# A change to a kernel

A Trainium2 kernel in raw Bass. Each change is traced through the code before it is run; then its result is given, and at the end why.

## The inputs

From the reference program:

~~~python
kernel_name = 'mk_seq_postln_d2_jaxref_r8_5b15f9'
~~~

The reference program's inputs, by name, type and shape:

~~~text
L0_attn_x: float32 [1, 1024, 512]
L0_attn_w_attn: float32 [1536, 512]
L0_attn_w_proj: float32 [512, 512]
L0_attn_adapter_wte: float32 [10, 512]
L0_attn_gating: float32 [1]
L0_ffn_Wq: float32 [64, 512]
L0_ffn_Wr: float32 [48, 64]
L0_ffn_aux_keys: float32 [128, 64]
L0_ffn_aux_values: float32 [128, 512]
L0_ffn_Wvd: float32 [32, 512]
L0_ffn_Wvu: float32 [512, 32]
L0_ffn_Wu1: float32 [128, 512]
L0_ffn_bu1: float32 [128]
L0_ffn_Wu2: float32 [1, 128]
L0_ffn_bu2: float32 [1]
L0_ffn_gate_w1: float32 []
L0_ffn_gate_bias: float32 []
L0_ffn_log_rel: float32 [128]
L1_attn_Wq: float32 [512, 512]
L1_attn_Wk: float32 [512, 128]
L1_attn_Wv: float32 [512, 128]
L1_attn_Wo: float32 [512, 512]
L1_ffn_gate_w: float32 [1376, 512]
L1_ffn_up_w: float32 [1376, 512]
L1_ffn_down_w: float32 [512, 1376]
L1_ffn_gate_scale: float32 []
L1_ffn_up_scale: float32 []
L1_ffn_down_scale: float32 []
~~~

## The kernel

This version passes the check below. Parts that the changes do not touch are left out, as marked.

~~~python
from contextlib import ExitStack
import numpy as np
import concourse.bass as bass
from concourse import mybir
F32 = mybir.dt.float32
BF16 = mybir.dt.bfloat16
ALU = mybir.AluOpType
ACT = mybir.ActivationFunctionType
AX = mybir.AxisListType.X
P = 128
T, C = 1024, 512
H, D = 32, 16
NT = T // P
KC = C // P
CH = T // 512
R = 4
NG = H // R
KV1 = 8
NPART = 3
PAIRS = [(0, 0), (1, 0), (2, 0), (0, 1), (1, 1), (0, 2)]
KS = len(PAIRS) * D
KM = KS + NPART
VW = 32
ADP = 10
HPT = P // D
BOT, RDIM, NSLOT, VB, HU = 64, 48, 128, 32, 128
INTER = 1376
NI = -(-INTER // P)
# ... lines 29 to 36 stand in the diff
    assert offset % 4 == 0 and (n * size) % 4 == 0
    ap = arena[0:parts, offset // 4:offset // 4 + n * size // 4]
    if dtype != F32:
        ap = ap.bitcast(dtype)
    if len(dims) > 1:
        names = "abcd"[:len(dims)]
        ap = ap.rearrange(f"p ({' '.join(names)}) -> p {' '.join(names)}",
                          **{k: int(v) for k, v in zip(names, dims)})
    return ap
class Chain:
    def __init__(self, engine, semaphore):
        self.engine, self.semaphore, self.count = engine, semaphore, 0
    def __call__(self, instruction):
        self.count += 1
        instruction.then_inc(self.semaphore, 1)
        self.engine.wait_ge(self.semaphore, self.count)
def build(nc, d, out):
    with ExitStack() as stack:
        def sb(name, shape, dtype=F32):
            return stack.enter_context(nc.sbuf_tensor(name, shape, dtype))
        x_tok = sb("x_tok", [P, NT, C])
        xT = sb("xT", [P, KC, T])
        v_tok = sb("v_tok", [P, NT, C])
        ident = sb("ident", [P, P])
        ident_b = sb("ident_b", [P, P], BF16)
        maskb = sb("maskb", [P, P], BF16)
        arena_o = sb("arena_o", [P, 8192])
        arena_s = sb("arena_s", [P, 12288])
        arena_p = sb("arena_p", [P, 4096])
        v_grp = sb("v_grp", [P, 2, NT, R, VW])
        arena_w = sb("arena_w", [P, 6144])
        arena_f = sb("arena_f", [P, 4096])
        small = sb("small", [P, 2600])
        psum = stack.enter_context(nc.psum_tensor("psum", [P, 8, 512], F32))
        q_parts = [nc.dram_tensor(f"q_parts{n}", [H, NPART, D, T], BF16, kind="Internal").ap()
                   for n in range(2)]
        k_parts = [nc.dram_tensor(f"k_parts{n}", [h, NPART, D, T], BF16, kind="Internal").ap()
                   for n, h in ((0, H), (1, KV1))]
        wq_b = view(small, 0, [KC, BOT])
        wr_b = view(small, 1024, [RDIM], parts=BOT)
        akey_b = view(small, 1216, [NSLOT], parts=BOT)
        av_b = view(small, 1728, [KC, NSLOT])
        wvd_b = view(small, 3776, [KC, VB])
        wvu_b = view(small, 4288, [C], parts=VB)
        wu1_b = view(small, 6336, [KC, HU])
        wu2_b = view(small, 8384, [1])
        bu1_b = view(small, 8388, [1])
        logrel_b = view(small, 8392, [NSLOT])
        scal = view(small, 8904, [7])
        bu2, gate_w1, gate_bias, gating, s_gate, s_up, s_down = (scal[:, n:n + 1] for n in range(7))
        ones = view(small, 8932, [P])
        eps = view(small, 9444, [1])
        load_and_project(nc, d, 0, dict(
            x_tok=x_tok, xT=xT, v_tok=v_tok, arena_o=arena_o, arena_p=arena_p, arena_w=arena_w,
            arena_f=arena_f, ident=ident, ident_b=ident_b, maskb=maskb, psum=psum, v_grp=v_grp,
            arena_s=arena_s, q_parts=q_parts[0], k_parts=k_parts[0], ones=ones, eps=eps,
            small_loads=[
# ... lines 94 to 96 left out
                *[(scal[:, n:n + 1], d[k]) for n, k in enumerate(
# ... lines 98 to 100 left out
        attention(nc, 0, arena_o, arena_s, arena_p, v_tok, v_grp, ident_b, maskb,
                  q_parts[0], k_parts[0], psum)
        finish_attention(nc, 0, d, x_tok, xT, v_tok, arena_o, arena_s, arena_w,
# ... lines 104 to 107 left out
        load_and_project(nc, d, 1, dict(
            x_tok=x_tok, xT=xT, v_tok=v_tok, arena_o=arena_o, arena_p=arena_p, arena_w=arena_w,
            arena_f=arena_f, ident=ident, ident_b=ident_b, maskb=maskb, psum=psum, v_grp=v_grp,
            arena_s=arena_s, q_parts=q_parts[1], k_parts=k_parts[1], ones=ones, eps=eps, small_loads=[]))
        attention(nc, 1, arena_o, arena_s, arena_p, v_tok, v_grp, ident_b, maskb,
                  q_parts[1], k_parts[1], psum)
        finish_attention(nc, 1, d, x_tok, xT, v_tok, arena_o, arena_s, arena_w,
                         view(arena_w, 12288, [KC, C]), ident, eps, psum)
        swiglu(nc, d, x_tok, xT, arena_o, arena_s, arena_f, s_gate, s_up, s_down, eps, psum, out)
class Phase:
# ... lines 118 to 122 left out
    def sem(self, name):
        self.sems.append(self.nc.alloc_semaphore(f"{self.name}_{name}"))
        return self.sems[-1]
    def block(self):
        return self.stack.enter_context(self.nc.Block())
    def __exit__(self, *what):
        self.stack.__exit__(*what)
        if self.recycle and what[0] is None:
            self.nc.clear_and_free_semaphores(self.sems)
            self.nc.all_engine_barrier()
def load_and_project(nc, d, layer, m):
    nk = 4 if layer == 0 else 1
    n_out = C + nk * P + (C if layer == 0 else P)
    vw = C if layer == 0 else P
    w = view(m["arena_w"], 0, [KC, n_out])
    cos = view(m["arena_p"], 0, [T])
    sin = view(m["arena_p"], 4096, [T])
    parts = view(m["arena_p"], 8192, [2, NPART, 512], BF16)
    rot = view(m["arena_p"], 8192 + 6144, [P])
    q_rot = view(m["arena_o"], 0, [KC, T])
# ... lines 143 to 146 left out
    psum, xT, v_tok = m["psum"], m["xT"], m["v_tok"]
    units = [("q", t, c) for t in range(KC) for c in range(CH)] \
        + [("k", t, c) for t in range(nk) for c in range(CH)]
# ... lines 150 to 153 left out
    with Phase(nc, f"proj{layer}") as ph:
# ... lines 155 to 163 left out
        def _(sp):
            n_loads = 0
            if layer == 0:
                for k in range(KC):
                    sp.dma_start(xT[:, k, :], d["xT"][P * k:P * k + P, :]).then_inc(loaded, 16)
                    sp.dma_start(w[:, k, :], d["w0"][P * k:P * k + P, :]).then_inc(loaded, 16)
                    n_loads += 2
            sp.dma_start(rot, d["rot"]).then_inc(tables, 16)
            sp.dma_start(cos, d[f"cos{layer}"]).then_inc(tables, 16)
            sp.dma_start(sin, d[f"sin{layer}"]).then_inc(tables, 16)
            if layer == 0:
                n_aux = 0
                for dst, src in ((m["ident"][:, :], d["ident"]),
                                 (view(m["arena_f"], 0, [KC, C]), d["wo0"].rearrange("(k p) n -> p k n", p=P)),
                                 *m["small_loads"]):
                    if len(dst.shape) == 3 and len(src.shape) == 2:
                        src = src.rearrange("p (k n) -> p k n", k=KC)
                    sp.dma_start(dst, src).then_inc(aux_loaded, 16)
                    n_aux += 1
            for n, (kind, t, c) in enumerate(units):
                sp.wait_ge(lo_ready, n + 1)
                dest = m["q_parts"] if kind == "q" else m["k_parts"]
                for j in range(NPART):
                    sp.dma_start(dest[HPT * t:HPT * t + HPT, j, :, 512 * c:512 * c + 512],
                                 parts[:, n % 2, j, :]).then_inc(stored[n % 2], 16)
            for side in range(2):
                sp.wait_ge(stored[side], 16 * NPART * (n_units // 2))
            if layer == 0:
                sp.wait_ge(aux_loaded, 16 * n_aux)
        @block.tensor
        def _(pe):
            if layer == 0:
# ... lines 196 to 204 left out
            for n, (kind, t, c) in enumerate(units):
                if n >= 2:
                    pe.wait_ge(raw_ready, n - 1)
                col = (0 if kind == "q" else C) + P * t
                for k in range(KC):
                    last = pe.matmul(psum[:, n % 2, :], w[:, k, col:col + P],
# ... lines 211 to 223 left out
        def _(act):
            def high(n):
                act.wait_ge(sum_ready, n + 1)
                if n >= 2:
                    act.wait_ge(stored[n % 2], 16 * NPART * (n // 2))
                act.copy(parts[:, n % 2, 0, :], rotated(n)).then_inc(hi_ready, 1)
            for n in range(n_units):
# ... lines 231 to 234 left out
                act.copy(raw[:, n % 2, :], psum[:, n % 2, :]).then_inc(raw_ready, 1)
# ... lines 236 to 238 left out
            for t in range(NT):
                act.wait_ge(v_ready, t + 1)
                act.copy(v_tok[:, t, 0:vw], psum[:, 4 + t % 2, 0:vw]).then_inc(v_copied, 1)
        @block.vector
        def _(dve):
# ... lines 244 to 250 left out
            for n, (kind, t, c) in enumerate(units):
# ... lines 252 to 260 left out
        def _(pool):
            if layer == 0:
                pool.memset(m["v_grp"][:, :, :, :, D:VW], 1.0).then_inc(consts, 1)
                pool.memset(m["ones"], 1.0).then_inc(consts, 1)
                pool.memset(m["eps"], EPS).then_inc(consts, 1)
                pool.memset(m["maskb"][:, :], 0.0).then_inc(consts, 1)
                pool.memset(m["ident_b"][:, :], 0.0).then_inc(consts, 1)
                pool.wait_ge(consts, 5)
                pool.affine_select(out=m["maskb"][:, :], in_=m["maskb"][:, :], compare_op=ALU.is_ge,
                                   fill=-BIG, base=0, pattern=[[-1, P]], channel_multiplier=1)\
                    .then_inc(consts, 1)
                pool.affine_select(out=m["ident_b"][:, :], in_=m["ident_b"][:, :],
                                   compare_op=ALU.not_equal, fill=1.0, base=0, pattern=[[-1, P]],
# ... lines 274 to 276 left out
            for n, (kind, t, c) in enumerate(units):
# ... lines 278 to 293 left out
def adapter(nc, d, y_ad, arena_o, arena_w, arena_f, ident, gating, psum):
    q_rot = view(arena_o, 0, [KC, T])
    w = view(arena_w, 0, [KC, 3 * C])
    AW = HPT * ADP
    HT = NT // 2
# ... lines 299 to 303 left out
    mx = view(arena_f, 12864, [HT, H])
# ... lines 305 to 307 left out
    def heads(a):
        return a.rearrange("p t (h a) -> p t h a", a=ADP)
    with Phase(nc, "adapter") as ph:
        loaded, chain_s = ph.sem("loaded"), ph.sem("chain")
        kv_ready, bd_ready = ph.sem("kv_ready"), ph.sem("bd_ready")
        scores_ready, shifted, exped, prob_ready = (ph.sem(n) for n in
                                                    ("scores_ready", "shifted", "exped", "prob_ready"))
# ... lines 315 to 318 left out
        def _(sp):
            sp.dma_start(a_rep, d["a_repT"].rearrange("(k p) n -> p k n", p=P)).then_inc(loaded, 16)
            sp.dma_start(hm_k, d["hm_k"]).then_inc(loaded, 16)
            sp.dma_start(hm_v, d["hm_v"]).then_inc(loaded, 16)
            sp.wait_ge(loaded, 48)
        @block.tensor
        def _(pe):
# ... lines 326 to 335 left out
            for half in range(2):
# ... lines 337 to 343 left out
                last.then_inc(scores_ready, 1)
# ... lines 345 to 361 left out
        def _(act):
            for half in range(2):
# ... lines 364 to 367 left out
                for i in range(HT):
                    n = HT * half + i
                    act.wait_ge(pT_ready, n + 1)
                    if n >= 2:
                        act.wait_ge(y_ready, n - 1)
                    act.copy(pT[:, n % 2, :, :], psum[0:AW, 4 + n % 2, :].rearrange(
                        "p (t q) -> p t q", q=P)).then_inc(pT_copied, 1)
                    act.wait_ge(y_ready, n + 1)
                    act.copy(y_ad[:, n, :], psum[:, 6 + n % 2, :]).then_inc(y_copied, 1)
        @block.vector
        def _(dve):
            link = Chain(dve, chain_s)
            dve.wait_ge(kv_ready, 1)
            dve.wait_ge(loaded, 48)
            link(dve.tensor_tensor(
                ak_bd.rearrange("p t (h a) -> p t h a", a=ADP),
                psum[:, 6, 0:KC * ADP].rearrange("p (t o a) -> p t o a", o=1, a=ADP)
                .broadcast_to([P, KC, HPT, ADP]),
                hm_k.rearrange("p (t h a) -> p t h a", t=1, a=1).broadcast_to([P, KC, HPT, ADP]),
                ALU.mult))
            dve.tensor_tensor(
                av_bd.rearrange("p t (h f) -> p t h f", f=D),
                psum[0:AW, 7, :].rearrange("p (t h f) -> p t h f", h=HPT, f=D),
                hm_v.rearrange("p (t h f) -> p t h f", t=1, f=1).broadcast_to([AW, KC, HPT, D]),
                ALU.mult).then_inc(bd_ready, 1)
            for half in range(2):
                dve.wait_ge(scores_ready, half + 1)
                if half:
                    dve.wait_ge(exped, 1)
                ps = heads(psum[:, 0:HT, 0:H * ADP])
                wide = [P, HT, H, ADP]
                link(dve.tensor_reduce(mx, ps, AX, ALU.max))
                dve.tensor_tensor(heads(sc), ps, mx.rearrange("p t (h o) -> p t h o", o=1)
                                  .broadcast_to(wide), ALU.subtract).then_inc(shifted, 1)
                dve.wait_ge(exped, half + 1)
                dve.wait_ge(shifted, half + 1)
                link(dve.tensor_reduce(mx, heads(prob), AX, ALU.add))
                link(dve.reciprocal(mx, mx))
                link(dve.tensor_scalar(mx, mx, gating, None, ALU.mult))
                dve.tensor_tensor(heads(prob), heads(prob), mx.rearrange("p t (h o) -> p t h o", o=1)
                                  .broadcast_to(wide), ALU.mult).then_inc(prob_ready, 1)
def attention(nc, layer, arena_o, arena_s, arena_p, v_tok, v_grp, ident_b, maskb,
              q_parts, k_parts, psum):
    kr = R if layer == 0 else 1
    scale = float(D) ** -0.5
    q_st = view(arena_s, 0, [2, CH, R * 512], BF16)
    k_max = view(arena_s, 16384, [2, R * T], BF16)
    k_exp = view(arena_s, 32768, [2, R * T], BF16)
    pr = view(arena_p, 0, [NP_RING, 2, 512])
    o_raw = view(arena_o, 0, [NG, T])
    with Phase(nc, f"att{layer}", recycle=layer == 0) as ph, ExitStack() as own:
        mx = own.enter_context(nc.sbuf_tensor(f"mx{layer}", [P, CH, R * 4], F32))
        md = own.enter_context(nc.sbuf_tensor(f"md{layer}", [P, R * 4], F32))
        mst = own.enter_context(nc.sbuf_tensor(f"mst{layer}", [P, 2, NPART, R * 4], BF16))
        mT = own.enter_context(nc.sbuf_tensor(f"mT{layer}", [NPART * R * 4, 2, P], BF16))
        q_loaded = [[ph.sem(f"q_loaded{s}{c}") for c in range(CH)] for s in range(2)]
        max_loaded = [[ph.sem(f"max_loaded{s}{c}") for c in range(CH)] for s in range(2)]
# ... lines 425 to 455 stand in the diff
        def _(sp):
            def load_q(g, s, c):
                for j0, n in ((0, 3), (3, 2), (5, 1)):
                    sp.dma_start(
                        q_st[D * j0:D * (j0 + n), s, c, :].rearrange("p (h t) -> p h t", h=R),
                        q_parts[bass.ds(R * g, R), 0:n, :, 512 * c:512 * c + 512]
                        .rearrange("h j d t -> j d h t")).then_inc(q_loaded[s][c], 16)
            def load_k(g, s, dst, sem):
                for j, (_, kp) in enumerate(PAIRS):
                    sp.dma_start(
# ... lines 466 to 677 stand in the diff
            pool.memset(k_exp[KS:KM, 0, :], -1.0).then_inc(rows, 1)
# ... lines 679 to 703 stand in the diff
                                               channel_multiplier=-1).then_inc(masked, 1)
                        if c == 0 and not (last and a == 1):
                            load_v(g + 1, 1 - a)
            pairs(pool, body)
def norm_stats(dve, link, src, stats):
    link(dve.bn_stats(stats[:, 0:6], src))
    return dve.bn_aggr(stats[:, 6:8], stats[:, 0:6])
def norm_root(act, stats, eps):
    return act.activation(stats[:, 8:9], stats[:, 7:8], ACT.Sqrt, bias=eps)
def norm_apply(dve, link, dst, src, stats):
    link(dve.reciprocal(stats[:, 8:9], stats[:, 8:9]))
    return dve.tensor_scalar(dst, src, stats[:, 6:7], stats[:, 8:9], ALU.subtract, ALU.mult)
def finish_attention(nc, layer, d, x_tok, xT, v_tok, arena_o, arena_s, arena_w, w_out, ident, eps, psum):
    o_raw = view(arena_o, 0, [NG, T])
    y = view(arena_s, 0, [2, C])
    yT = view(arena_s, 4096, [2, KC, P])
    h = view(arena_s, 8192, [2, C])
    rec = view(arena_s, 12288, [H])
    stats = view(arena_s, 12416, [2, 9])
    with Phase(nc, f"fin{layer}") as ph:
        x_loaded, chain_s = ph.sem("x_loaded"), ph.sem("chain")
        oT_ready, y_ready, yT_ready, yT_copied = (ph.sem(n) for n in
                                                  ("oT_ready", "y_ready", "yT_ready", "yT_copied"))
        z_ready, x_ready, xT_ready, xT_copied = (ph.sem(n) for n in
                                                 ("z_ready", "x_ready", "xT_ready", "xT_copied"))
        z_added, var_ready, dev_ready = ph.sem("z_added"), ph.sem("var_ready"), ph.sem("dev_ready")
        block = ph.block()
        @block.sync
        def _(sp):
            if layer == 0:
                sp.dma_start(v_tok[:, :, :], d["x"].rearrange("(t p) c -> p t c", p=P))\
                    .then_inc(x_loaded, 16)
                w_next = view(arena_w, 0, [KC, C + 2 * P])
                sp.dma_start(w_next, d["w1"].rearrange("(k p) n -> p k n", p=P)).then_inc(x_loaded, 16)
                sp.dma_start(view(arena_w, 12288, [KC, C]), d["wo1"].rearrange("(k p) n -> p k n", p=P))\
                    .then_inc(x_loaded, 16)
                sp.wait_ge(x_loaded, 48)
        @block.tensor
        def _(pe):
            for s in range(NT + 4):
                if s < NT:
                    t = s
                    if t >= 2:
                        pe.wait_ge(y_ready, t - 1)
                    for g in range(NG):
                        last = pe.transpose(psum[:, 2 * (t % 2) + g // 4, P * (g % 4):P * (g % 4) + P],
                                            o_raw[:, g, P * t:P * t + P], ident[:, :])
                    last.then_inc(oT_ready, 1)
                if 0 <= s - 1 < NT:
                    t = s - 1
                    pe.wait_ge(y_ready, t + 1)
                    if t >= 1:
                        pe.wait_ge(yT_copied, t)
                    for k in range(KC):
                        last = pe.transpose(psum[:, 4, P * k:P * k + P],
# ... lines 759 to 779 left out
        def _(act):
            for s in range(NT + 4):
                if 0 <= s - 1 < NT:
# ... lines 783 to 786 left out
                    act.copy(yT[:, t % 2, :, :], psum[:, 4, :].rearrange("p (k q) -> p k q", q=P))\
# ... lines 788 to 792 left out
                if 0 <= s - 4 < NT:
                    t = s - 4
                    act.wait_ge(xT_ready, t + 1)
                    act.copy(xT[:, :, P * t:P * t + P], psum[:, 6, :].rearrange("p (k q) -> p k q", q=P))\
                        .then_inc(xT_copied, 1)
        @block.vector
        def _(dve):
            link = Chain(dve, chain_s)
            if layer == 0:
                dve.wait_ge(x_loaded, 48)
            for s in range(NT + 3):
                if s < NT:
# ... lines 805 to 811 left out
                    link(dve.reciprocal(rec, o[:, :, D]))
                    out_y = y[:, t % 2, :].rearrange("p (h f) -> p h f", f=D)
                    mul = dve.tensor_tensor(out_y, o[:, :, 0:D], rec.rearrange("p (h o) -> p h o", o=1)
                                            .broadcast_to([P, H, D]), ALU.mult)
                    if layer == 0:
# ... lines 817 to 819 left out
                if 0 <= s - 2 < NT:
# ... lines 821 to 825 left out
                    res = v_tok[:, t, :] if layer == 0 else x_tok[:, t, :]
# ... lines 827 to 834 left out
def lookup(nc, d, x_tok, xT, arena_o, arena_s, ident, ones, eps, psum, wq, wr, akey, av, wvd, wvu,
           wu1, wu2, bu1, logrel, bu2, gate_w1, gate_bias):
    hid = view(arena_o, 0, [T])
    query = view(arena_o, 4096, [T], parts=BOT)
    rq = view(arena_o, 8192, [T], parts=RDIM)
    rs = view(arena_o, 12288, [NT, NSLOT])
    at = view(arena_o, 16384, [NT, NSLOT])
    rest = view(arena_o, 20480, [NT, NSLOT])
    wT = view(arena_o, 24576, [T])
# ... lines 844 to 856 left out
    with Phase(nc, "lookup") as ph:
# ... lines 858 to 872 left out
        def _(pe):
            for c in range(CH):
# ... lines 875 to 878 left out
            for c in range(CH):
# ... lines 880 to 891 left out
            for c in range(CH):
# ... lines 893 to 910 left out
            for t in range(NT):
                last = pe.transpose(psum[:, t // 4, P * (t % 4):P * (t % 4) + P], at[:, t, :], ident[:, :])
# ... lines 913 to 931 left out
        def _(act):
            for c in range(CH):
# ... lines 934 to 936 left out
            for c in range(CH):
                act.wait_ge(qh_ready, 3 + c)
                act.copy(query[:, 512 * c:512 * c + 512], psum[0:BOT, 2 + c, :]).then_inc(qh_copied, 1)
            act.wait_ge(pre, 1)
            act.copy(rk, psum[0:RDIM, 4, 0:NSLOT]).then_inc(pre_copied, 1)
            act.copy(dn, psum[0:VB, 5, 0:NSLOT]).then_inc(pre_copied, 1)
            act.wait_ge(pre, 2)
            act.copy(vals, psum[:, 6, :]).then_inc(pre_copied, 1)
            act.wait_ge(qh_ready, 5)
            act.copy(rq.rearrange("p (c t) -> p c t", c=CH), psum[0:RDIM, 4:6, :]).then_inc(qh_copied, 1)
# ... lines 947 to 953 left out
            act.activation(at, rest, ACT.Exp).then_inc(exped, 1)
            act.wait_ge(wT_ready, 1)
            act.copy(wT.rearrange("p (c t) -> p c t", c=CH), psum[:, 0:2, :]).then_inc(wT_copied, 1)
            act.wait_ge(gate_ready, 1)
            for s in range(NT + 3):
# ... lines 959 to 969 left out
                if s >= 3:
                    t = s - 3
                    act.wait_ge(xT_ready, t + 1)
                    act.copy(xT[:, :, P * t:P * t + P], psum[:, 6 + t % 2, :]
                             .rearrange("p (k q) -> p k q", q=P)).then_inc(xT_copied, 1)
        @block.vector
        def _(dve):
# ... lines 977 to 982 left out
            dve.tensor_reduce(lvs, lv, AX, ALU.add).then_inc(lvs_ready, 1)
            dve.wait_ge(mean_ready, 1)
            link(dve.tensor_scalar(lvs, psum[:, 5, 0:1], 1.0 / T, 1e-6, ALU.mult, ALU.add))
# ... lines 986 to 1004 left out
            dve.scalar_tensor_tensor(out=at, in0=ps[1], scalar=last_exp, in1=lr,
# ... lines 1006 to 1013 left out
            link(dve.scalar_tensor_tensor(out=at, in0=rs, scalar=-BIG, in1=at,
                                          op0=ALU.mult, op1=ALU.add))
            link(dve.tensor_reduce(mxs, at, AX, ALU.max))
            dve.tensor_tensor(rest, at, mxs.rearrange("p (t o) -> p t o", o=1)
                              .broadcast_to([P, NT, NSLOT]), ALU.subtract).then_inc(shifted, 1)
            dve.wait_ge(exped, 1)
            link(dve.tensor_reduce(sums, at, AX, ALU.add))
# ... lines 1021 to 1036 left out
def swiglu(nc, d, x_tok, xT, arena_o, arena_s, arena_f, s_gate, s_up, s_down, eps, psum, out):
# ... lines 1038 to 1041 left out
    inter = view(arena_s, 0, [NI, T])
    stats = view(arena_s, NI * T * 4, [2, 9])
    with Phase(nc, "swiglu") as ph:
# ... lines 1045 to 1052 left out
        def _(sp):
            for i in range(NI):
                if i >= 4:
                    sp.wait_ge(gu_ready, 2 * (i - 4) + 2)
                sp.dma_start(w_in[:, i % 4, :, :, :], d["w_in"][i]
                             .rearrange("p (u k n) -> p u k n", u=2, k=KC)).then_inc(w_loaded[i % 4], 16)
                if i == 3:
                    sp.dma_start(w_down[:, 0:NI - 1, :], d["w_down"][0:P * (NI - 1), :]
                                 .rearrange("(i p) n -> p i n", p=P)).then_inc(wd_loaded, 16)
                    sp.dma_start(w_down[0:rows[-1], NI - 1, :], d["w_down"][P * (NI - 1):, :])\
                        .then_inc(wd_loaded, 16)
            for t in range(NT):
                sp.wait_ge(x_ready, t + 1)
                sp.dma_start(out[P * t:P * t + P, :], x_tok[:, t, :]).then_inc(stored, 16)
            sp.wait_ge(stored, 16 * NT)
        @block.tensor
        def _(pe):
            for i in range(NI):
                pe.wait_ge(w_loaded[i % 4], 16 * (i // 4 + 1))
                for c in range(CH):
                    n = CH * i + c
# ... lines 1074 to 1083 left out
            pe.wait_ge(inter_ready, CH * NI)
# ... lines 1085 to 1092 left out
        def _(act):
            for i in range(NI):
                for c in range(CH):
                    n = CH * i + c
# ... lines 1097 to 1105 left out
        def _(dve):
            link = Chain(dve, chain_s)
            for i in range(NI):
                for c in range(CH):
                    n = CH * i + c
# ... lines 1111 to 1127 left out
def _rope(base):
    theta = (1.0 / np.float32(base) ** (np.arange(0, D, 2, dtype=np.float32) / np.float32(D))).astype(np.float32)
    angle = np.outer(np.arange(T, dtype=np.float32), theta).astype(np.float32)
    angle = np.concatenate([angle, angle], axis=1).T
    return (np.tile(np.cos(angle), (HPT, 1)).astype(np.float32),
            np.tile(np.sin(angle), (HPT, 1)).astype(np.float32))
def _constants():
# ... lines 1135 to 1137 left out
    for h in range(HPT):
        for i in range(D // 2):
            rot[D * h + D // 2 + i, D * h + i] = -1.0
            rot[D * h + i, D * h + D // 2 + i] = 1.0
    eye = np.eye(P, dtype=np.float32)
    hm_k = (np.arange(P)[:, None] // D == np.arange(HPT)[None]).astype(np.float32)
    hm_v = (np.arange(HPT * ADP)[:, None] // ADP == np.arange(HPT)[None]).astype(np.float32)
    return dict(cos0=cos0, sin0=sin0, cos1=cos1, sin1=sin1, rot=rot, ident=eye, hm_k=hm_k, hm_v=hm_v)
def kernel(**inputs):
# ... lines 1147 to 1150 left out
    col = lambda v: np.broadcast_to(np.asarray(v).reshape(1, -1), (P, np.asarray(v).size)).copy()
    w_in = np.zeros((NI, P, 2, KC, P), np.float32)
    for u, name in enumerate(["L1_ffn_gate_w", "L1_ffn_up_w"]):
        wT = a[name].T.reshape(KC, P, INTER)
# ... lines 1155 to 1158 left out
    d = dict(
        x=x0, xT=x0.T, w0=a["L0_attn_w_attn"].T, wo0=a["L0_attn_w_proj"].T,
        a_repT=np.tile(a["L0_attn_adapter_wte"].T, (1, HPT)), gating=col(a["L0_attn_gating"]),
        f_wqT=tiles(a["L0_ffn_Wq"].T), f_wrT=a["L0_ffn_Wr"].T, f_akeyT=a["L0_ffn_aux_keys"].T,
        f_avT=tiles(a["L0_ffn_aux_values"].T), f_wvdT=tiles(a["L0_ffn_Wvd"].T),
        f_wvuT=a["L0_ffn_Wvu"].T, f_wu1T=tiles(a["L0_ffn_Wu1"].T), f_wu2T=a["L0_ffn_Wu2"].T,
        f_bu1=a["L0_ffn_bu1"].reshape(HU, 1), f_logrel=col(a["L0_ffn_log_rel"]),
        f_bu2=col(a["L0_ffn_bu2"]), f_gate_w1=col(a["L0_ffn_gate_w1"]),
        f_gate_bias=col(a["L0_ffn_gate_bias"]),
        w1=np.concatenate([a["L1_attn_Wq"], a["L1_attn_Wk"], a["L1_attn_Wv"]], axis=1),
        wo1=a["L1_attn_Wo"], w_in=w_in.reshape(NI, P, -1), w_down=a["L1_ffn_down_w"].T,
        s_gate=col(a["L1_ffn_gate_scale"]), s_up=col(a["L1_ffn_up_scale"]),
        s_down=col(a["L1_ffn_down_scale"]), **_constants())
    nc = bacc.Bacc("TRN2", target_bir_lowering=False, num_devices=1)
    arrays, aps = {}, {}
    for name, v in d.items():
        v = np.ascontiguousarray(v)
        arrays[f"in_{name}"] = v
        aps[name] = nc.dram_tensor(f"in_{name}", v.shape, mybir.dt.from_np(v.dtype),
                                   kind="ExternalInput").ap()
    out = nc.dram_tensor("out", [T, C], F32, kind="ExternalOutput").ap()
    build(nc, aps, out)
    r = run(nc, [arrays], core_ids=[0])
    return np.asarray(r.results[0]["out"]).reshape(1, T, C)
~~~

## The check

Each version is built for the chip and then run in the instruction-level simulator with its race detector on. The run must end, and the outputs must be finite and agree with the reference within bounds. A version can fail by a data race, a semaphore race, a deadlock, NaN or inf, wrong values, a read of memory that it has not written, or a refusal by the build. The simulator fills memory that was never written with NaN and refuses most reads of bytes that still belong to an earlier tile.

## Change 1, to the kernel above

~~~diff
--- before.py
+++ after.py
@@ -29,8 +29,6 @@
 EPS = 1e-5
 BIG = 1e30
 NP_RING = 4
-S2_RING = 2
-AHEAD = 2
 def view(arena, offset, dims, dtype=F32, parts=P):
     n = int(np.prod(dims))
     size = 4 if dtype == F32 else 2
@@ -425,31 +423,43 @@
         km_loaded = [ph.sem(f"km_loaded{s}") for s in range(2)]
         ke_loaded = [ph.sem(f"ke_loaded{s}") for s in range(2)]
         qk_ready, qk_taken = ph.sem("qk_ready"), ph.sem("qk_taken")
-        max_ready, maxT_ready, maxT_copied = ph.sem("max_ready"), ph.sem("maxT_ready"), ph.sem("maxT_copied")
+        max_ready, dve_link = ph.sem("max_ready"), ph.sem("dve_link")
         scores_ready, exp_ready = ph.sem("scores_ready"), ph.sem("exp_ready")
         masked, pv_done = ph.sem("masked"), ph.sem("pv_done")
         o_copied, vg_ready, rows = ph.sem("o_copied"), ph.sem("vg_ready"), ph.sem("rows")
-        dve_link, passed = ph.sem("dve_link"), ph.sem("passed")
+        passed_pe, passed_pool = ph.sem("passed_pe"), ph.sem("passed_pool")
         block = ph.block()
-        n_blocks = [2 * 4 * (c + 1) for c in range(CH)]
-        BG = sum(n_blocks)
-        first_block = [0, n_blocks[0]]
-        n_pieces = [4 * R * (c + 1) for c in range(CH)]
-        PG = sum(n_pieces)
-        first_piece = [0, n_pieces[0]]
+        n_tiles = [4 * (c + 1) for c in range(CH)]
+        first_half = [0, 2 * n_tiles[0]]
+        BG = 2 * sum(n_tiles)
         DG = 2 * 4 * CH
-        LINKS = 4
-        assert BG % NP_RING == 0 and BG % S2_RING == 0 and PG % 2 == 0
-        def piece(c, j):
-            per = c + 1
-            i, r, kc = j // (R * per), j // per % R, j % per
-            return i, r, kc, (512 if kc < c else P * (i + 1))
-        def shape(c, b):
-            kt, hp = b // 2, b % 2
-            return kt, hp, max(0, P * kt - 512 * c)
+        assert BG % NP_RING == 0
+        def pieces(c):
+            out = []
+            for i in range(4):
+                for kc in range(c):
+                    out += [(i, (r,), kc, 512) for r in range(R)]
+                heads = [(0, 1), (2, 3)] if i < 2 else [(r,) for r in range(R)]
+                out += [(i, hs, c, P * (i + 1)) for hs in heads]
+            return out
+        def entries(c, with_pieces=True, with_t=True):
+            out = list(pieces(c)) if with_pieces else []
+            if with_t:
+                out.insert(min(2, len(out)), "T")
+            return out
+        RING = (4, 5, 7)
+        first0 = len(entries(0, with_t=False))
+        start = first0 + len(entries(1))
+        n_entries = [len(entries(c)) for c in range(CH)]
+        EG = sum(n_entries)
+        assert EG % len(RING) == 0
+        def first_entry(g, c):
+            at = start + (n_entries[0] if c else 0)
+            return EG * g + at, at
+        def first_column(c, kt):
+            return max(0, P * kt - 512 * c)
         def pairs(engine, body):
-            body(0, False)
-            with engine.Fori(1, NG // 2 - 1) as pair:
+            with engine.Fori(0, NG // 2 - 1) as pair:
                 body(pair, False)
             body(NG // 2 - 1, True)
         @block.sync
@@ -466,212 +476,215 @@
                         dst[D * j:D * j + D, s, 0:kr * T].rearrange("p (h t) -> p h t", h=kr),
                         k_parts[bass.ds(kr * g, kr), kp, :, :].rearrange("h d t -> d h t"))\
                         .then_inc(sem[s], 16)
-            def load_max(unit, s, c):
-                sp.wait_ge(maxT_copied, unit + 1)
+            def load_max(entry, s, c):
+                sp.wait_ge(qk_taken, entry + 1)
                 for j in range(NPART):
                     sp.dma_start(q_st[KS + j:KS + j + 1, s, c, :].rearrange("p (i t) -> p i t", t=P),
-                                 mT[R * 4 * j:R * 4 * (j + 1), c, :])\
-                        .then_inc(max_loaded[s][c], 16)
+                                 mT[R * 4 * j:R * 4 * (j + 1), c, :]).then_inc(max_loaded[s][c], 16)
             load_q(0, 0, 0)
             load_k(0, 0, k_max, km_loaded)
             load_q(0, 0, 1)
             load_k(0, 0, k_exp, ke_loaded)
             load_q(1, 1, 0)
             load_k(1, 1, k_max, km_loaded)
-            load_max(0, 0, 0)
+            load_max(first0 + 2, 0, 0)
             def body(pair, last):
                 for a in range(2):
                     g = 2 * pair + a
-                    load_max(2 * g + 1, a, 1)
-                    if last and a == 1:
+                    alone = last and a == 1
+                    load_max(first_entry(g, 0)[0] + (0 if alone else 2), a, 1)
+                    if alone:
                         break
-                    if not (isinstance(pair, int) and g == 0):
-                        sp.wait_ge(scores_ready, BG * g)
+                    sp.wait_ge(scores_ready, BG * g + 1)
                     load_q(g + 1, 1 - a, 1)
                     load_k(g + 1, 1 - a, k_exp, ke_loaded)
-                    load_max(2 * g + 2, 1 - a, 0)
+                    load_max(first_entry(g, 1)[0] + 2, 1 - a, 0)
                     if last:
                         continue
-                    sp.wait_ge(scores_ready, BG * g + n_blocks[0])
+                    sp.wait_ge(scores_ready, BG * g + first_half[1])
                     load_q(g + 2, a, 0)
-                    sp.wait_ge(qk_ready, PG * g + PG)
+                    sp.wait_ge(qk_ready, first_entry(g, 0)[0])
                     load_k(g + 2, a, k_max, km_loaded)
             pairs(sp, body)
         @block.tensor
         def _(pe):
-            def max_piece(pair, s, c, j):
-                G = 2 * pair + s
-                i, r, kc, width = piece(c, j)
-                n = first_piece[c] + j
-                if j == 0:
+            def entry(number, at, what, pair, s, c, first):
+                if at >= len(RING):
+                    pe.wait_ge(qk_taken, number - len(RING) + 1)
+                bank = RING[at % len(RING)]
+                if what == "T":
+                    tc = 1 - c
+                    pe.wait_ge(max_ready, 2 * (2 * pair + s) + c)
+                    pe.sem_inc(passed_pe, 1)
+                    pe.transpose(psum[0:NPART * R * 4, bank, 0:P // 2].bitcast(BF16),
+                                 mst[:, tc, :, :].rearrange("p j i -> p (j i)"), ident_b[:, :])\
+                        .then_inc(qk_ready, 1)
+                    return
+                i, heads, kc, width = what
+                if first:
                     pe.wait_ge(q_loaded[s][c], 48 * pair + 48)
                     if c == 0:
                         pe.wait_ge(km_loaded[s], 96 * pair + 96)
-                if not (isinstance(G, int) and PG * G + n < 2):
-                    pe.wait_ge(qk_taken, PG * G + n - 1)
-                bank = psum[:, 4 + n % 2, :]
-                kh = r if layer == 0 else 0
-                diagonal = kc == c
-                last = pe.matmul(bank[:, 0:width], q_st[0:KS, s, c, 512 * r + P * i:512 * r + P * i + P],
-                                 k_max[0:KS, s, T * kh + 512 * kc:T * kh + 512 * kc + width],
-                                 start=True, stop=not diagonal)
-                if diagonal:
-                    last = pe.matmul(bank[:, width - P:width], ident_b[:, :], maskb[:, :],
-                                     start=False, stop=True)
+                for n, r in enumerate(heads):
+                    kh = r if layer == 0 else 0
+                    last = pe.matmul(psum[:, bank, width * n:width * n + width],
+                                     q_st[0:KS, s, c, 512 * r + P * i:512 * r + P * i + P],
+                                     k_max[0:KS, s, T * kh + 512 * kc:T * kh + 512 * kc + width],
+                                     start=True, stop=kc < c)
+                    if kc == c:
+                        last = pe.matmul(psum[:, bank, width * (n + 1) - P:width * (n + 1)],
+                                         ident_b[:, :], maskb[:, :], start=False, stop=True)
                 last.then_inc(qk_ready, 1)
-            def max_transpose(unit, c):
-                pe.wait_ge(max_ready, unit + 1)
-                if not (isinstance(unit, int) and unit == 0):
-                    pe.wait_ge(maxT_copied, unit)
-                pe.sem_inc(passed, 1)
-                pe.transpose(psum[0:NPART * R * 4, 7, 0:P // 2].bitcast(BF16),
-                             mst[:, c, :, :].rearrange("p j i -> p (j i)"), ident_b[:, :])\
-                    .then_inc(maxT_ready, 1)
-            def scores(pair, s, c, b):
-                g = 2 * pair + s
-                kt, hp, o = shape(c, b)
-                n = first_block[c] + b
-                if b == 0:
+            def scores(pair, s, c, kt, hp):
+                n = first_half[c] + 2 * kt + hp
+                o = first_column(c, kt)
+                if kt == 0 and hp == 0:
                     pe.wait_ge(max_loaded[s][c], 48 * pair + 48)
                     if c == 0:
                         pe.wait_ge(ke_loaded[s], 96 * pair + 96)
-                if not (isinstance(g, int) and BG * g + n < S2_RING):
-                    pe.wait_ge(exp_ready, BG * g + n - S2_RING + 1)
+                if not (isinstance(pair, int) and pair == 0 and n < 2):
+                    pe.wait_ge(exp_ready, BG * (2 * pair + s) + n - 1)
                 for h in range(2):
                     r = 2 * hp + h
                     kh = r if layer == 0 else 0
-                    last = pe.matmul(psum[:, 2 * (n % S2_RING) + h, o:512],
+                    last = pe.matmul(psum[:, 2 * hp + h, o:512],
                                      k_exp[0:KM, s, T * kh + P * kt:T * kh + P * kt + P],
                                      q_st[0:KM, s, c, 512 * r + o:512 * r + 512],
                                      start=True, stop=True)
                 last.then_inc(scores_ready, 1)
-            def values(g, s, c, b):
-                kt, hp, o = shape(c, b)
-                n = first_block[c] + b
+            def values(pair, s, c, kt):
+                g = 2 * pair + s
+                n = first_half[c] + 2 * kt
+                o = first_column(c, kt)
                 if kt >= 4 * c:
-                    pe.wait_ge(masked, DG * g + b + 1)
+                    pe.wait_ge(masked, DG * g + 2 * kt + 2)
                 else:
-                    pe.wait_ge(exp_ready, BG * g + n + 1)
-                if b == 0:
+                    pe.wait_ge(exp_ready, BG * g + n + 2)
+                if kt == 0:
                     if c == 0:
                         pe.wait_ge(vg_ready, g + 1)
-                    if not (isinstance(g, int) and 2 * g + c == 0):
-                        pe.wait_ge(o_copied, 2 * g + c)
-                for h in range(2):
-                    r = 2 * hp + h
+                    pe.wait_ge(o_copied, 2 * g + c + 1)
+                for r in range(R):
                     last = pe.matmul(psum[32 * r:32 * r + VW, 6, o:512],
                                      v_grp[:, s, kt, r if layer == 0 else 0, :],
-                                     pr[:, n % NP_RING, h, o:512],
+                                     pr[:, (n + r // 2) % NP_RING, r % 2, o:512],
                                      start=kt == 0, stop=kt == 4 * c + 3, tile_position=(0, 32 * r))
-                last.then_inc(pv_done, 1)
+                last.then_inc(pv_done, 2)
+            pe.sem_inc(pv_done, NP_RING)
             pe.wait_ge(rows, 2)
-            for j in range(n_pieces[0]):
-                max_piece(0, 0, 0, j)
-            max_transpose(0, 0)
-            for j in range(n_pieces[1]):
-                max_piece(0, 0, 1, j)
-            for b in range(AHEAD):
-                scores(0, 0, 0, b)
+            for n, what in enumerate(entries(0, with_t=False)):
+                entry(n, n, what, 0, 0, 0, n == 0)
+            for n, what in enumerate(entries(1)):
+                entry(first0 + n, first0 + n, what, 0, 0, 1, n == 0)
+            scores(0, 0, 0, 0, 0)
+            scores(0, 0, 0, 0, 1)
             def body(pair, last):
                 for a in range(2):
-                    g = 2 * pair + a
-                    ahead = not (last and a == 1)
+                    alone = last and a == 1
                     nxt = (pair, 1) if a == 0 else (pair + 1, 0)
                     for c in range(CH):
-                        nb = n_blocks[c]
-                        for b in range(nb):
-                            if b + AHEAD < nb:
-                                scores(pair, a, c, b + AHEAD)
+                        todo = entries(c, not alone, not (alone and c == 1))
+                        number, at = first_entry(2 * pair + a, c)
+                        done = [0, 0]
+                        def slot():
+                            done[0] += 1
+                            n_slots = 1 if alone else 4 * n_tiles[c]
+                            while done[1] < min(len(todo), len(todo) * done[0] // n_slots):
+                                entry(number + done[1], at + done[1], todo[done[1]], *nxt, c,
+                                      done[1] == 0)
+                                done[1] += 1
+                        for kt in range(n_tiles[c]):
+                            if kt + 1 < n_tiles[c]:
+                                ahead = (pair, a, c, kt + 1)
                             elif c == 0:
-                                scores(pair, a, 1, b + AHEAD - nb)
-                            elif ahead:
-                                scores(*nxt, 0, b + AHEAD - nb)
-                            if ahead:
-                                for j in (2 * b, 2 * b + 1):
-                                    max_piece(*nxt, c, j)
-                            values(g, a, c, b)
-                            if b == 3:
-                                if c == 0:
-                                    max_transpose(2 * g + 1, 1)
-                                elif ahead:
-                                    max_transpose(2 * g + 2, 0)
+                                ahead = (pair, a, 1, 0)
+                            else:
+                                ahead = None if alone else (*nxt, 0, 0)
+                            for hp in range(2):
+                                if ahead:
+                                    scores(*ahead, hp)
+                                slot()
+                            slot()
+                            values(pair, a, c, kt)
+                            slot()
             pairs(pe, body)
         @block.scalar
         def _(act):
             def exp(g, c, b):
-                kt, hp, o = shape(c, b)
-                n = first_block[c] + b
+                n = first_half[c] + b
+                o = first_column(c, b // 2)
                 act.wait_ge(scores_ready, BG * g + n + 1)
-                if not (isinstance(g, int) and BG * g + n < NP_RING):
-                    act.wait_ge(pv_done, BG * g + n - NP_RING + 1)
+                act.wait_ge(pv_done, BG * g + n + 1)
                 act.activation(pr[:, n % NP_RING, :, o:512],
-                               psum[:, 2 * (n % S2_RING):2 * (n % S2_RING) + 2, o:512],
+                               psum[:, 2 * (b % 2):2 * (b % 2) + 2, o:512],
                                ACT.Exp, scale=scale).then_inc(exp_ready, 1)
             def copy_o(g, c):
-                act.wait_ge(pv_done, BG * g + first_block[c] + n_blocks[c])
-                act.copy(o_raw[:, bass.ds(g, 1), 512 * c:512 * c + 512] if not isinstance(g, int)
-                         else o_raw[:, g, 512 * c:512 * c + 512], psum[:, 6, :]).then_inc(o_copied, 1)
-            def copy_max(unit, c):
-                act.wait_ge(maxT_ready, unit + 1)
-                act.copy(mT[:, c, :], psum[0:NPART * R * 4, 7, 0:P // 2].bitcast(BF16))\
-                    .then_inc(maxT_copied, 1)
-            copy_max(0, 0)
+                act.wait_ge(pv_done, NP_RING + BG * g + first_half[c] + 2 * n_tiles[c])
+                act.copy(o_raw[:, bass.ds(g, 1), 512 * c:512 * c + 512], psum[:, 6, :])\
+                    .then_inc(o_copied, 1)
+            act.sem_inc(o_copied, 1)
+            exp(0, 0, 0)
             def body(pair, last):
                 for a in range(2):
                     g = 2 * pair + a
-                    for c in range(CH):
-                        for b in range(n_blocks[c]):
-                            exp(g, c, b)
-                            if b == 0:
-                                if c == 1:
-                                    copy_o(g, 0)
-                                elif not (isinstance(g, int) and g == 0):
-                                    copy_o(g - 1, 1)
-                            if b == 5:
-                                if c == 0:
-                                    copy_max(2 * g + 1, 1)
-                                elif not (last and a == 1):
-                                    copy_max(2 * g + 2, 0)
-                if last:
-                    copy_o(NG - 1, 1)
+                    for b in range(1, 2 * n_tiles[0]):
+                        exp(g, 0, b)
+                    exp(g, 1, 0)
+                    copy_o(g, 0)
+                    for b in range(1, 2 * n_tiles[1]):
+                        exp(g, 1, b)
+                    if not (last and a == 1):
+                        exp(g + 1, 0, 0)
+                    copy_o(g, 1)
             pairs(act, body)
         @block.vector
         def _(dve):
-            def maxima(G, c):
-                for j in range(n_pieces[c]):
-                    i, r, kc, width = piece(c, j)
-                    n = first_piece[c] + j
-                    dve.wait_ge(qk_ready, PG * G + n + 1)
-                    if j == 0 and not (isinstance(G, int) and G == 0 and c == 0):
+            LINKS = [3, 4]
+            def unit(number, at, todo, G, c):
+                for n, what in enumerate(todo):
+                    bank = RING[(at + n) % len(RING)]
+                    dve.wait_ge(qk_ready, number + n + 1)
+                    if what == "T":
+                        dve.tensor_copy(mT[:, 1 - c, :],
+                                        psum[0:NPART * R * 4, bank, 0:P // 2].bitcast(BF16))\
+                            .then_inc(qk_taken, 1)
+                        continue
+                    i, heads, kc, width = what
+                    if n == 0 and not (isinstance(G, int) and G == 0 and c == 0):
                         dve.wait_ge(max_ready, 2 * G + c)
-                    dve.tensor_reduce(mx[:, kc, 4 * r + i:4 * r + i + 1], psum[:, 4 + n % 2, 0:width],
-                                      AX, ALU.max).then_inc(qk_taken, 1)
-                at = LINKS * (2 * G + c)
-                dve.wait_ge(qk_taken, PG * G + first_piece[c] + n_pieces[c])
+                    src = psum[:, bank, 0:width * len(heads)]
+                    if len(heads) > 1:
+                        src = src.rearrange("p (h k) -> p h k", h=len(heads))
+                    col = 4 * heads[0] + i
+                    dve.tensor_reduce(mx[:, kc, col:col + 4 * len(heads) - 3:4], src, AX, ALU.max)\
+                        .then_inc(qk_taken, 1)
+                if len(todo) == 1:
+                    return
+                base = sum(LINKS) * G + (LINKS[0] if c else 0)
+                dve.wait_ge(qk_taken, number + len(todo))
                 if c == 1:
                     dve.tensor_tensor(mx[:, 0, :], mx[:, 0, :], mx[:, 1, :], ALU.max)\
                         .then_inc(dve_link, 1)
-                else:
-                    dve.sem_inc(dve_link, 1)
-                dve.wait_ge(dve_link, at + 1)
-                if not (isinstance(G, int) and G == 0):
-                    dve.wait_ge(maxT_ready, 2 * G + c - 1)
+                    dve.wait_ge(dve_link, base + 1)
+                    base = base + 1
                 dve.tensor_copy(mst[:, c, 0, :], mx[:, 0, :]).then_inc(dve_link, 1)
-                dve.wait_ge(dve_link, at + 2)
+                dve.wait_ge(dve_link, base + 1)
                 dve.tensor_tensor(md[:, :], mx[:, 0, :], mst[:, c, 0, :], ALU.subtract)\
                     .then_inc(dve_link, 1)
-                dve.wait_ge(dve_link, at + 3)
+                dve.wait_ge(dve_link, base + 2)
                 dve.tensor_copy(mst[:, c, 1, :], md[:, :]).then_inc(dve_link, 1)
-                dve.wait_ge(dve_link, at + 4)
+                dve.wait_ge(dve_link, base + 3)
                 dve.tensor_tensor(mst[:, c, 2, :], md[:, :], mst[:, c, 1, :], ALU.subtract)\
                     .then_inc(max_ready, 1)
-            maxima(0, 0)
-            maxima(0, 1)
+            unit(0, 0, entries(0, with_t=False), 0, 0)
+            unit(first0, first0, entries(1), 0, 1)
             def body(pair, last):
                 for a in range(2):
-                    if not (last and a == 1):
-                        for c in range(CH):
-                            maxima(2 * pair + a + 1, c)
+                    alone = last and a == 1
+                    for c in range(CH):
+                        if not (alone and c == 1):
+                            unit(*first_entry(2 * pair + a, c), entries(c, not alone),
+                                 2 * pair + a + 1, c)
             pairs(dve, body)
         @block.gpsimd
         def _(pool):
@@ -679,25 +692,23 @@
             pool.memset(k_exp[KS:KM, 1, :], -1.0).then_inc(rows, 1)
             vgw = kr * D
             def load_v(g, s):
-                if not (isinstance(g, int) and g < 2):
-                    pool.wait_ge(pv_done, BG * g - BG)
-                src = v_tok[:, :, bass.ds(vgw * g, vgw)] if not isinstance(g, int) \
-                    else v_tok[:, :, vgw * g:vgw * g + vgw]
+                pool.wait_ge(pv_done, NP_RING + BG * g - BG)
                 pool.tensor_copy(v_grp[:, s, :, 0:kr, 0:D],
-                                 src.rearrange("p t (r f) -> p t r f", f=D)).then_inc(vg_ready, 1)
+                                 v_tok[:, :, bass.ds(vgw * g, vgw)]
+                                 .rearrange("p t (r f) -> p t r f", f=D)).then_inc(vg_ready, 1)
             pool.wait_ge(rows, 2)
-            load_v(0, 0)
+            pool.tensor_copy(v_grp[:, 0, :, 0:kr, 0:D],
+                             v_tok[:, :, 0:vgw].rearrange("p t (r f) -> p t r f", f=D))\
+                .then_inc(vg_ready, 1)
             def body(pair, last):
                 for a in range(2):
                     g = 2 * pair + a
                     for c in range(CH):
-                        for b in range(n_blocks[c]):
-                            kt, hp, o = shape(c, b)
-                            n = first_block[c] + b
-                            if kt < 4 * c:
-                                continue
+                        for b in range(8 * c, 8 * c + 8):
+                            n = first_half[c] + b
+                            o = first_column(c, b // 2)
                             pool.wait_ge(exp_ready, BG * g + n + 1)
-                            pool.sem_inc(passed, 1)
+                            pool.sem_inc(passed_pool, 1)
                             tri = pr[:, n % NP_RING, :, o:o + P]
                             pool.affine_select(out=tri, in_=tri, compare_op=ALU.is_ge, fill=0.0,
                                                base=0, pattern=[[0, 2], [1, P]],
~~~

### Trace

1. The diff, in order.
 - `S2_RING` and `AHEAD` go.
 - Semaphores: `maxT_ready`, `maxT_copied` and `passed` go; `passed_pe` and `passed_pool` come.
 - New `pieces`, `entries`, `RING = (4, 5, 7)`, `first_entry`, `first_column`; `Fori` starts at 0.
 - SP: `load_max` waits on `qk_taken`; the `scores_ready` wait becomes `BG*g + 1`.
 - PE: max pieces and the transpose "T" share banks 4, 5, 7; two heads may share one bank; `pv_done` starts at 4 and rises by 2.
 - ACT: `copy_max` goes; `o_copied` starts at 1; `exp` runs one block ahead.
 - DVE: copies `mT`, writes stepped `mx` columns, `LINKS = [3, 4]`.
 - Pool: guards become biased waits.

2. Counts. `pieces(0)`: i=0,1 give 2 each and i=2,3 give 4 each, so 12. `pieces(1)`: 6+6+8+8 = 28. With T, 13 and 29, so EG=42, divisible by 3. `first0`=12, `start`=41. `first_entry(g,0)` = 42g+41 and `first_entry(g,1)` = 42g+54. The bank from `at % 3` agrees with `number % 3` because 42g is a multiple of 3. Group 0 takes 0..40 and group 1 takes 41..82. The last T is number 42*7+41 = 335.

3. Does every entry get issued? `slot()` runs four times per kt: 16 times for c=0 and 32 for c=1. 13*16//16 = 13 and 29*32//32 = 29. In the lone last group `n_slots` is 1, so the single T goes at the first slot, and c=1 has an empty list. DVE walks the same lists in the same order. Counts agree.

4. Is a ring bank reused too early? PE waits `qk_taken >= number - 2`, meaning entry number-3 is consumed; DVE increments `qk_taken` for pieces and T alike. Bank 7 at entry 2 is rewritten at entry 5 after taken ≥ 3. No PE write meets a DVE read of the same bank.

5. Two heads in a bank. Widths are 128*2=256 and 256*2=512 fp32, within 2 KiB. The order is head 0 start, head 0 mask add, head 1 start, head 1 mask add. The Trainium skill's PSUM page says a starting matmul clears the bits of the whole bank, not the data. Head 0 receives nothing after head 1 starts, so its sum stands. The mask slice `width*(n+1)-P` falls on each head's last 128 columns.

6. DVE reduce. For heads (2,3), i=1: col=9, slice 9:14:4 names 9 and 13, which are 4r+i. Input [P,2,256], output [P,2]. A single head gives one column. The operands are one PSUM input and an SBUF output, legal for VectorE.

7. Same-engine links on DVE. c=0 increments `dve_link` three times, with `max_ready` on the fourth op; c=1 adds the max first, so four. Bases 7G and 7G+3 match. First unit: waits 1, 2, 3. Unit (0,1): base 3, waits 4, 5, 6, 7. `wait_ge(qk_taken, number + len(todo))` orders the reduces before `mx` is read. At n=0, `max_ready >= 2G+c` orders old `mx` and `md` reads before new writes.

8. The removed `maxT_ready` wait protected `mst`. Can DVE overwrite `mst[:, 0]` while the transpose still reads it? T in `entries(1)` of G reads unit (G,0). DVE waits `qk_ready` for that T before finishing unit (G,1), hence before unit (G+1,0). For `mst[:, 1]`, T sits in `entries(0)` of G+1, and its DVE wait precedes unit (G+1,1). Closed. T's own wait `2G+c` names the right unit: G=1, c=0 waits 2, after (0,1).

9. Is `mT` overwritten while a DMA reads it? `mT[:, 0]` for G is loaded to `q_st`; PE waits `max_loaded[s][0]` before scores of (G,0), and only later issues the T for G+1, whose `qk_ready` DVE awaits. `mT[:, 1]`: PE waits `max_loaded[s][1]` at scores (G,1,0), and the next T with tc=1 is in the following group. `load_max` waits 14+1 first, then 43+1, 56+1, and 335+1 alone, each exactly the T entry. Ordered both ways.

10. SP rewrites. At g, scores ≥ 24g+1 means all scores of g-1 are done, since the skill's TensorE page says matmuls complete in program order. So `q_st[1-a,1]`, `k_exp[1-a]` and the max rows of slot 1-a are free. For g+2, c=0, scores ≥ 24g+8 covers all eight blocks of c=0. `k_max` waits `qk_ready >= 42g+41`, which covers group g's final piece. At g=0 the wait for 1 needs only loads already issued.

11. Scores and exp. n's parity is hp, banks 2hp and 2hp+1; ACT reads `2*(b%2)`. Scores n waits `exp_ready >= 24g+n-1`, so exp n-2 is done. First two skip. For the next group n=0 waits 24(g+1)-1.

12. `pv_done`: exp n waits biased n+1, so really n-3; slot n-4 is consumed. n=4 needs 5 and gets 6 after kt=0. The early `sem_inc` of 4 precedes any values matmul, because those wait on exp; no other engine increments it. Is an increment of 2 on a matmul a refusal? The skill states the usual compute increment as 1, but no builder check appears in the code. This remains a small risk.

13. Cycle around c=0 to c=1: PE issues scores (1,0) with both hp before values kt=3. Exp 8 needs real pv ≥ 5 (kt=2 gives 6). `copy_o(g,0)` needs real 8 from kt=3, whose masks need exp 7, already issued. Then exp 9 follows. Values (c=1, kt=0) waits `o_copied >= 2g+2`, given by the initial 1 plus 2g+1 copies. At the end, exp of g+1 block 0 needs real 24g+21, met by kt=6, and scores (g+1,0,0) precede values kt=7; its T and load came early in c=1. No cycle. T at index 2 waits on units whose entries are all already issued.

14. Masks: c=0 counts 2..8, c=1 kt=4..7 waits 10..16, and Pool's b 8..15 gives 9..16. `load_v(g+1)` waits 4+24g: group g-1 finished with that slot. The last pair uses ints through `bass.ds`, as `q_parts` already does.

15. Forecast: the riskiest new access is DVE's `mT` copy against the DMA read of `mT`, closed by PE's `max_loaded` wait ahead of the next T. Left over is only the builder's view of increments of 2 and stepped slices. A pass is expected.

Verdict before the run: it passes the check (chance of passing: 83 in 100).

### Result

The version passed the check.

## Why change 1 passed

A near version deadlocked:

~~~text
DeadlockException: Deadlock detected!
simulate(): machine quiescent with 6 timeline(s) still parked — deadlock:
  Core 0: SP waits for DVE, DVE waits for PE, PE waits for SP.
  The program has branches, so an instruction said to be still to come may never run.
  Core 0: SP is stuck at I-1182 (DMACopy, kernel.py:482): att0_qk_taken (Sem143) is 335 and must be >= 336. DVE I-3706 (TensorCopy, kernel.py:647) would add 1, but DVE is stuck at it.
  Core 0: DVE is stuck at I-3706 (TensorCopy, kernel.py:647): att0_qk_ready (Sem142) is 335 and must be >= 336. PE I-2531 (Matmult, kernel.py:519) would add 1, but comes 10 instructions after I-2517, where PE is stuck.
[cut]
~~~

From that version to this one:

~~~diff
--- before.py
+++ after.py
@@ -589,5 +589,6 @@
                         def slot():
                             done[0] += 1
-                            while done[1] < len(todo) * done[0] // (4 * n_tiles[c]):
+                            n_slots = 1 if alone else 4 * n_tiles[c]
+                            while done[1] < min(len(todo), len(todo) * done[0] // n_slots):
                                 entry(number + done[1], at + done[1], todo[done[1]], *nxt, c,
                                       done[1] == 0)
~~~

The place most easily broken is the last group, where only the transpose "T" remains in `entries(0, False, True)`. It is entry 42\*7+41 = 335. SP's `load_max` for it waits `qk_taken` ≥ 336, and PE's `scores(pair, a, 1, 0, 0)`, issued ahead at kt=3 of c=0, waits `max_loaded[s][1]`, which that load raises. So T must precede those scores on PE.

`n_slots = 1 if alone else 4 * n_tiles[c]` ensures it: `done[0]` = 1 gives 1, and T is issued at kt=0. The near version used 16 slots; 1\*done//16 stays 0 until the sixteenth slot, after `values` of kt=3 and so behind the scores. Its message shows that ring: `qk_taken` 335 needing 336 at SP, `qk_ready` 335 needing 336 at DVE, and T ten instructions after PE's stuck I-2517. The message says PE waits for SP; the wait on `max_loaded` is the likely instruction, as its line is cut.

In other groups T has index 2: 13\*4//16 = 3 and 29\*4//32 = 3, so it is issued by the fourth slot, still at kt=0. The rule comes from the code: each engine issues in program order, so what a wait needs must not stand behind it.

The trace in hindsight. The forecast was right. Step 3 decided it, with "`n_slots` is 1, so the single T goes at the first slot", joined to step 9's wait for 335+1. The trace did not join them: step 13's cycle check treats T "at index 2" and never runs the last group, where T stands alone and the scores of c=1 depend on it. The result settles step 12's open doubt on an increment of 2 and step 15's on stepped slices: neither the builder nor the simulator refused them. Whether a chip accepts them was not run.

To carry over. When work is spread over slots by an integer quotient, run the group whose list is shortest, and check that its entry is issued before the same engine's wait that depends on it through other engines and a DMA.
